# A change to a kernel

A Trainium2 kernel in raw Bass. Each change is traced through the code before it is run; then its result is given, and at the end why.

## The inputs

From the reference program:

~~~python
kernel_name = 'mk_decoder_postln_d1_seqx_r4_a7d312'
~~~

The reference program's inputs, by name, type and shape:

~~~text
x: float32 [16, 128, 256]
ctx_1024: float32 [16, 128, 256]
L0_attn_A: float32 [64, 64]
L0_attn_Bw: float32 [64, 256]
L0_attn_Bb: float32 [64]
L0_attn_Cw: float32 [256, 64]
L0_attn_Cb: float32 [256]
L0_attn_Dw: float32 [256, 256]
L0_attn_Db: float32 [256]
L0_attn_W_ih: float32 [384, 256]
L0_attn_b_ih: float32 [384]
L0_attn_W_hh: float32 [384, 128]
L0_attn_b_hh: float32 [384]
L0_attn_proj_w: float32 [256, 128]
L0_attn_proj_b: float32 [256]
L0_attn_gate_w: float32 [2, 256]
L0_attn_gate_b: float32 [2]
L0_xattn_Wq: float32 [256, 256]
L0_xattn_Wk: float32 [256, 256]
L0_xattn_Wv: float32 [256, 256]
L0_ffn_gate_w: float32 [256, 8]
L0_ffn_gate_b: float32 [8]
L0_ffn_w1: float32 [8, 256, 1024]
L0_ffn_b1: float32 [8, 1024]
L0_ffn_w2: float32 [8, 1024, 256]
L0_ffn_b2: float32 [8, 256]
~~~

## The kernel

This version passes the check below. Parts that the changes do not touch are left out, as marked.

~~~python
from contextlib import ExitStack
import concourse.bass as bass
from concourse import mybir
F32 = mybir.dt.float32
U32 = mybir.dt.uint32
F16 = mybir.dt.float16
BF16 = mybir.dt.bfloat16
ALU = mybir.AluOpType
ACT = mybir.ActivationFunctionType
AX = mybir.AxisListType
B, N, D = 16, 128, 256
SSM, RNN = 64, 128
FF, E = 1024, 8
S = B * N
CAP = int(1.25 * S / E)
CT = -(-CAP // 128)
P = 128
ST = P // B
TILES = S // P
CH = 2 * ST
CHUNKS = N // CH
HD = D // P
FK = FF // P
EPS = 1e-5
Q_UP, K_UP, V_UP = 2.0 ** 7, 2.0 ** 12, 2.0 ** 12
TINY = 1e-24
PAIRS = ((0, 0), (1, 0), (0, 1))
W_UP = 2.0 ** 11
V_STEP = 12
RET_DOWN = 2.0 ** -8
CC = {}
# ... lines 32 to 37 left out
CW = _at
def mk_decoder_kernel(nc, xtok, xT, ctxT, consts, AbE, BwT, CwE, DwT, W_ihT, b_rows, bsel, iota, W_hhT, projT,
                      gateT, gate_b, WqT, WkT, WvT, rgwT, rgb, w1, b1, w2, b2, out):
    x2_d = nc.dram_tensor("x2_d", (S, D), F32, kind="Internal").ap()
    ybuf = nc.dram_tensor("ybuf", (2 * S, D), F32, kind="Internal").ap()
    with ExitStack() as ctx:
        def sb(name, shape, dt=F32):
            return ctx.enter_context(nc.sbuf_tensor(name, shape, dt))
        def sem(name):
            return ctx.enter_context(nc.semaphore(name))
        cst = sb("cst", [P, CW])
        def con(name):
            return cst[:, CC[name][0]:CC[name][1]]
# ... lines 51 to 92 left out
        def view(a, at, *dims):
            w = 1
            for d_ in dims:
                w *= d_
            ap = a[:, at:at + w]
            return ap if len(dims) == 1 else ap.rearrange("p (a b) -> p a b", a=dims[0])
# ... lines 99 to 102 left out
        kp = [sb(f"kp{i}", [P, HD, S], F16) for i in range(2)]
# ... lines 104 to 110 left out
        und = sb("und", [P, 3])
# ... lines 112 to 121 left out
        x1R = sb("x1R", [P, HD, 2 * P])
        tm = sb("tm", [P, 4, 2 * P])
        wsq = tm[:, 0:HD, :]
        qr = sb("qr", [P, HD, 2 * P])
        qp = [sb(f"qp{i}", [P, HD, B, CH], F16) for i in range(2)]
        ret = sb("ret", [P, B, CH])
        rp = [sb(f"rp{i}", [P, B, CH], F16) for i in range(2)]
        sT = sb("sT", [P, HD, 2 * P])
# ... lines 130 to 181 left out
        def quarter(a1, a2, p):
            return a1[:, :, p * FF // 2:(p + 1) * FF // 2] if p < 2 else a2[:, (p - 2) * FK // 2:(p - 1) * FK // 2, :]
# ... lines 184 to 198 left out
        bank = [ctx.enter_context(nc.psum_tensor(f"bank{i}", [P, 512], F32)) for i in range(8)]
        RZ = bank[0:2]
        NS = bank[2:4]
        FB = bank[4]
        QB = bank[5]
        TB = bank[6]
        SC = bank[7]
        NW = 2 * ST * B
# ... lines 207 to 216 left out
        def ev(ap):
            return ap.rearrange("p (c two) -> p c two", two=2)[:, :, 0]
        def od(ap):
            return ap.rearrange("p (c two) -> p c two", two=2)[:, :, 1]
        def h_of(j, s):
            return od(hist[j][:, s * 2 * B:(s + 1) * 2 * B])
        def prev(j, s):
            return (j, s - 1) if s else (1 - j, ST - 1)
        def halves(bk):
            return bk[:, 0:2 * (P + E)].rearrange("p (h c) -> p h c", h=2)[:, :, 0:P]
        xT_d = xT.rearrange("(h p) c -> p h c", p=P)
# ... lines 228 to 232 left out
        def _(sp):
            def load_in(k, j, first=False):
                if not first:
                    sp.wait_ge(q["in_done"], k - 1)
                sp.dma_start(xin_t[j][:], xT_d[:, :, bass.ts(k, P)]).then_inc(q[f"xin{j}"], 16)
            def load_fin(k, j, first=False):
                if not first:
                    sp.wait_ge(q["fuse_b"], k - 1)
                sp.dma_start(xfin_t[j][:], xT_d[:, :, bass.ts(k, P)]).then_inc(q[f"xfin{j}"], 16)
                sp.dma_start(xres[j][:], xtok[bass.ts(k, P), :]).then_inc(q[f"xres{j}"], 16)
# ... lines 243 to 273 left out
            def store_x2(c):
                sp.wait_ge(q["x2_ready"], 2 * c + 3)
                sp.dma_start(x2_d[bass.ds(2 * c * P, 2 * P), :].rearrange("(k p) d -> p k d", p=P), x2[:, bass.ds(2 * c, 2), :]).then_inc(q["x2_st"], 16)
            def inputs(g):
                load_in(2 * g + 2, 0)
                load_fin(2 * g + 2, 0)
                load_in(2 * g + 3, 1)
                load_fin(2 * g + 3, 1)
# ... lines 282 to 307 left out
        def _(pool):
            def rot_k(i):
                pool.wait_ge(q["k_mul"], 4 * (i + 1))
                pool.tensor_tensor(kT[:, 0, bass.ts(i, 512)], ktm[:, 0, :], ktm[:, 1, :], ALU.subtract).then_inc(q["k_rot"], 1)
                pool.tensor_tensor(kT[:, 1, bass.ts(i, 512)], ktm[:, 2, :], ktm[:, 3, :], ALU.add).then_inc(q["k_rot"], 1)
            def rstd(var, eps, out_, ready, done, scratch, n):
                pool.wait_ge(var, n)
                pool.tensor_tensor(scratch[0], scratch[1], epst[:, 0:scratch[0].shape[-1]], ALU.add).then_inc(eps, 1)
                pool.wait_ge(eps, n)
                pool.tensor_tensor(out_, scratch[0], mhalf[:, 0:scratch[0].shape[-1]], ALU.pow).then_inc(done, 1)
            def rstd_1(n):
                rstd(q["var1"], q["eps1"], rs1[:], None, q["rstd1"], (ve1[:], mv1[:, 1:2]), n + 1)
            def rot_q(c):
                for h, op in enumerate((ALU.subtract, ALU.add)):
                    pool.wait_ge(q["qmul_ready"], 2 * c + h + 1)
                    pool.tensor_tensor(qr[:, h, :], tm[:, 2 * h, :], tm[:, 2 * h + 1, :], op).then_inc(q["qr_ready"], 1)
            def q_low(c):
                for h in range(HD):
                    pool.wait_ge(q["qh_ready"], 2 * c + h + 1)
                    pool.tensor_tensor(qp[1][:, h].rearrange("p b t -> p t b"), qr[:, h, :].rearrange("p (t b) -> p t b", b=B),
                                       qp[0][:, h].rearrange("p b t -> p t b"), ALU.subtract).then_inc(q["ql_ready"], 1)
            def ret_low(c):
                pool.wait_ge(q["rh_ready"], c + 1)
                pool.tensor_tensor(rp[1][:], ret[:], rp[0][:], ALU.subtract).then_inc(q["rl_ready"], 1)
            def rstd_2(c):
                rstd(q["var2"], q["eps2"], rs2[:], None, q["rstd2"], (ve2[:], mv2[:, :, 1]), c + 1)
            def iteration(g, A, M):
                if A:
                    rstd_1(2 * g - 2)
                    rstd_1(2 * g - 1)
                if M:
                    ret_low(g - 2)
                if A:
                    rot_q(g - 1)
                if M:
                    rstd_2(g - 2)
                if A:
                    q_low(g - 1)
            pool.memset(ones[:], 1.0).then_inc(q["init_p"], 1)
            pool.memset(mhalf[:], -0.5).then_inc(q["init_p"], 1)
            pool.memset(epst[:], EPS).then_inc(q["init_p"], 1)
            pool.wait_ge(q["init_v"], INIT_V)
            pool.wait_ge(q["init_p"], INIT_P)
            for i in range(8):
                pool.dma_start(ybuf[i * 4 * P:(i + 1) * 4 * P, :].rearrange("(k p) d -> p k d", p=P),
                               zero[:].unsqueeze(1).to_broadcast([P, 4, D])).then_inc(q["zrow"], 16)
            for i in range(4):
                rot_k(i)
            pool.wait_ge(q["nrm_done"], 1)
            pool.tensor_tensor(inv[:], nrm[:], mhalf[:], ALU.pow).then_inc(q["inv_done"], 1)
            iteration(0, False, False)
            iteration(1, True, False)
            with pool.Fori(2, CHUNKS) as g:
                iteration(g, True, True)
            rstd_1(TILES - 2)
            rstd_1(TILES - 1)
            ret_low(CHUNKS - 2)
            rot_q(CHUNKS - 1)
            rstd_2(CHUNKS - 2)
            q_low(CHUNKS - 1)
            ret_low(CHUNKS - 1)
            rstd_2(CHUNKS - 1)
            for j in range(2):
                w = slice(j * TILES, (j + 1) * TILES)
                pool.wait_ge(q["hi1_ready"], j + 1)
                pool.tensor_tensor(hit[:, w, :], hi1[:, w, :], con("tok").unsqueeze(2).to_broadcast([P, TILES, E * CT]),
                                   ALU.mult).then_inc(q["hit_ready"], 1)
            def norms(e):
                pool.wait_ge(q["wnrm_ready"], 2 * e + 2)
                pool.tensor_tensor(winv[e % 2][:], wnrm[e % 2][:], mhalf[:, 0:2], ALU.pow).then_inc(q["winv_ready"], 1)
            norms(0)
            pool.wait_ge(q["x2_st"], 16 * CHUNKS)
            pool.wait_ge(q["gix_ready"], 1)
            def slots(e):
                for c in range(CT):
                    yield c, min(P, CAP - c * P), slice(e * CT + c, e * CT + c + 1)
            def gather(e):
                if e >= 2:
                    pool.wait_ge(q["xtr_ready"], e - 1)
                for c, m, col in slots(e):
                    pool.indirect_dma_start(
                        xe[e % 2][0:m, c, :], None, x2_d[:, :], bass.IndirectOffsetOnAxis(ap=gix[0:m, col], axis=0),
                        bounds_check=S - 1, oob_is_err=False).then_inc(q[f"xe{e % 2}"], 16)
            def scatter(e):
                pool.wait_ge(q["yt_ready"], 2 * e + 2)
                for c, m, col in slots(e):
                    pool.indirect_dma_start(
                        ybuf[:, :], bass.IndirectOffsetOnAxis(ap=six[0:m, col], axis=0), yt[e % 2][0:m, c, :], None,
                        bounds_check=2 * S - 1, oob_is_err=False).then_inc(q[f"yst{e % 2}"], 16)
# ... lines 397 to 408 left out
            def first_choice(c):
                pool.wait_ge(q["c_w"], c + 1)
                if c >= 2:
                    pool.wait_ge(q["c_b"], 2 * c - 3)
                pool.tensor_tensor(ca[2 * c % 4], yg[c][:, 0, :], x2[:, 2 * c, :], ALU.add).then_inc(q["c_even"], 1)
            def rstd_3(c):
                pool.wait_ge(q["var3"], c + 1)
                pool.tensor_tensor(ng3[:, c, :], zero[:, 0:2], mv3[:, c, :, 0], ALU.subtract).then_inc(q["neg3"], 1)
                pool.tensor_tensor(ve3[:], mv3[:, c, :, 1], epst[:, 0:2], ALU.add).then_inc(q["eps3"], 1)
                pool.wait_ge(q["eps3"], c + 1)
                pool.tensor_tensor(rs3[:, c, :], ve3[:], mhalf[:, 0:2], ALU.pow).then_inc(q["pow3"], 1)
                pool.wait_ge(q["neg3"], c + 1)
                pool.wait_ge(q["pow3"], c + 1)
                pool.tensor_tensor(nm3[:, c, :], ng3[:, c, :], rs3[:, c, :], ALU.mult).then_inc(q["rstd3"], 1)
# ... lines 423 to 428 left out
        def _(act):
            def rec(g, j, s):
                t = CH * g + ST * j + s
                act.wait_ge(q["rz_ready"], t + 1)
                nc.scalar.activation(od(rzb[:]), RZ[j][:, s * 2 * B:(s + 1) * 2 * B], ACT.Sigmoid).then_inc(q["r_ready"], 1)
                nc.scalar.activation(sgb[:], RZ[j][0:SSM, NW + s * B:NW + (s + 1) * B], ACT.Sigmoid).then_inc(q["sg_ready"], 1)
                act.wait_ge(q["npre_ready"], t + 1)
                nc.scalar.activation(od(nb[:]), od(ub[:]), ACT.Tanh).then_inc(q["n_ready"], 1)
            def gates(n):
                act.wait_ge(q["fin_ready"], n + 1)
                for i in range(2):
                    nc.scalar.activation(gxs[:, i:i + 1], TB[:, i:i + 1], ACT.Sigmoid, bias=gb[:, i:i + 1]).then_inc(q["gx_ready"], 1)
            def x1T_copy(c):
                act.wait_ge(q["x1tr_ready"], c + 1)
                for h in range(HD):
                    nc.scalar.copy(x1T[:, h, :], TB[:, h * 256:(h + 1) * 256]).then_inc(q["x1T_ready"], 1)
            def x1R_copy(c, first=False):
                act.wait_ge(q["x1T_ready"], 2 * c + 2)
                if not first:
                    act.wait_ge(q["res_ready"], 2 * c)
                nc.scalar.copy(x1R[:], x1T[:]).then_inc(q["x1R_ready"], 1)
            def q_high(c):
                for h in range(HD):
                    act.wait_ge(q["qr_ready"], 2 * c + h + 1)
                    nc.scalar.copy(qp[0][:, h].rearrange("p b t -> p t b"),
                                   qr[:, h, :].rearrange("p (t b) -> p t b", b=B)).then_inc(q["qh_ready"], 1)
            def ret_high(c):
                act.wait_ge(q["ret_ready"], c + 1)
                nc.scalar.copy(rp[0][:], ret[:]).then_inc(q["rh_ready"], 1)
            def w_square(i):
                if i == 0:
                    act.wait_ge(q["w_k"], 16)
                    act.wait_ge(q["w_att"], 32)
                else:
                    act.wait_ge(q["wsqs"], i)
                nc.scalar.activation(wsq, (wq, wk, wv)[i][:], ACT.Square, accum_out=sq[:, i:i + 1]).then_inc(q["wsqs"], 1)
            def v_out(b):
                act.wait_ge(q["v_mm"], b + 1)
                nc.scalar.copy(vt[:, b, :], QB[:, 0:D]).then_inc(q["v_copy"], 1)
            def k_high(i):
                act.wait_ge(q["k_rot"], 8)
                nc.scalar.activation(kp[0][:, i // 4, bass.ts(i % 4, 512)], kT[:, i // 4, bass.ts(i % 4, 512)], ACT.Copy,
                                     scale=scl[:, 1:2]).then_inc(q["kv_hi"], 1)
            def v_high(i):
                act.wait_ge(q["v_copy"], 2 * i + 2)
                nc.scalar.activation(vp[0][:, 2 * i:2 * i + 2, :], vt[:, 2 * i:2 * i + 2, :], ACT.Copy,
                                     scale=scl[:, 2:3]).then_inc(q["kv_hi"], 1)
            def iteration(g, A, M):
                for s in range(CH):
                    rec(g, s // ST, s % ST)
                    if A and s == 1:
# ... lines 480 to 488 left out
                    if A and s == 14:
                        q_high(g - 1)
                    if not A and 8 <= s < 11:
                        w_square(s - 8)
                    if not A and s >= V_STEP:
                        v_out(s - V_STEP)
                    if A and not M:
                        if s + CH - V_STEP < B:
                            v_out(s + CH - V_STEP)
                        if s == 0:
                            act.wait_ge(q["scl_done"], 1)
                        if s < 8:
                            k_high(s)
                        elif s < 12:
                            v_high(2 * s - 16)
                            v_high(2 * s - 15)
            act.wait_ge(q["init_v"], INIT_V)
            act.wait_ge(q["init_p"], INIT_P)
            act.wait_ge(q["w_rec"], 16 * 4)
            iteration(0, False, False)
            iteration(1, True, False)
            with act.Fori(2, CHUNKS) as g:
                iteration(g, True, True)
            gates(TILES - 1)
            ret_high(CHUNKS - 2)
            x1T_copy(CHUNKS - 1)
            x1R_copy(CHUNKS - 1)
            q_high(CHUNKS - 1)
            def squares(e, j, i):
                for p in range(4):
                    if p % 2 == 0:
                        act.wait_ge(q[f"w{p // 2 + 1}l{j}"], 16 * i + 16)
                    src = quarter(w1t[j], w2t[j], p)
                    if p > 1 or not (isinstance(e, int) and e == 0):
                        act.wait_ge(q["wsq_ready"], 5 * e + max(p - 1, 0))
                    nc.scalar.activation(wjunk[p % 2].rearrange("p (a b) -> p a b", a=src.shape[1]), src, ACT.Square,
                                         accum_out=wsum2[j][:, p // 2, p % 2:p % 2 + 1]).then_inc(q["wsq_ready"], 1)
                act.wait_ge(q["wsq_ready"], 5 * e + 3)
                nc.scalar.activation(wjunk[0][:, 0:FK], b1t[:, bass.ds(e * FK, FK)], ACT.Square,
                                     accum_out=wsum2[j][:, 0, 2:3]).then_inc(q["wsq_ready"], 1)
            def w_high(e, j, p):
                if p == 0:
                    act.wait_ge(q["wscl_ready"], 4 * e + 1)
                nc.scalar.activation(quarter(w1p[j][0], w2p[j][0], p), quarter(w1t[j], w2t[j], p), ACT.Copy,
                                     scale=wscl[j][:, p // 2:p // 2 + 1]).then_inc(q["w_hi"], 1)
            def exponentials(part, a, b):
                act.wait_ge(q["rt"], RT_EXP[part])
                nc.scalar.activation(pe_[:, a:b, :], pe_[:, a:b, :], ACT.Exp).then_inc(q["ract"], 1)
            exponentials(0, 0, TILES - 2)
            ret_high(CHUNKS - 1)
            act.wait_ge(q["w_late"], 80)
            squares(0, 0, 0)
            squares(1, 1, 0)
            exponentials(1, TILES - 2, TILES)
            def rows_high(e, j):
                act.wait_ge(q["xtr_ready"], e + 1)
                for h in range(HD):
                    nc.scalar.copy(xp[j][0][:, h, :], bank[h][:, 0:CAP]).then_inc(q["xhi_ready"], 1)
            def hidden(e, j, f):
                act.wait_ge(q["h_mm"], FK * e + f + 1)
                if f == 0:
                    act.wait_ge(q["wscl_ready"], 4 * e + 4)
                if f >= 4:
                    act.wait_ge(q["h_lo"], FK * e + f - 3)
                nc.scalar.activation(h32[:, f % 4, :], bank[2 + f % 4][:, 0:CAP], ACT.Relu,
                                     bias=b1s[j][:, f:f + 1]).then_inc(q["h32_ready"], 1)
            def expert(i, j):
                e = 2 * i + j
                last = isinstance(e, int) and e == E - 1
                for f in range(FK):
# ... lines 559 to 580 left out
            def weighted(c):
                act.wait_ge(q[f"yl{c}"], 32)
                nc.scalar.activation(yg[c][:, 0, :], yg[c][:, 0, :], ACT.Copy, scale=wt[:, 0, 2 * c:2 * c + 1]).then_inc(q["c_w"], 1)
# ... lines 584 to 596 left out
        def _(pe):
            def mm(out_, lhsT, rhs, start=True, stop=True):
                return nc.tensor.matmul(out_, lhsT, rhs, start=start, stop=stop, skip_group_check=True)
            def in_a(n, j):
                pe.wait_ge(q[f"xin{j}"], 16 * ((n - j) // 2 + 1) if isinstance(n, int) else 8 * n + (16 - 8 * j))
                mm(RZ[j][:, 0:NW], bzq[:, 0:RNN], bst[:, 0:NW], True, False)
                mm(NS[j][:, 0:NW], bzq[:, 0:RNN], bst[:, NW:2 * NW], True, False)
                in_half(j, 0)
            def in_half(j, h):
                for i in range(3):
                    if i < 2:
                        o = RZ[j][:, 0:NW].rearrange("p (s i b) -> p i s b", i=2, b=B)[:, i]
                    else:
                        o = NS[j][:, 0:NW].rearrange("p (s b two) -> p two s b", two=2, b=B)[:, 1]
                    mm(o, wih[:, h, i * RNN:(i + 1) * RNN], xin_t[j][:, h, :].rearrange("p (s b) -> p s b", b=B), False, False)
                return mm(RZ[j][0:SSM, NW:NW + P], bw[:, h, :], xin_t[j][:, h, :], False, False)
            def in_b(j):
                in_half(j, 1).then_inc(q["in_done"], 1)
            def rec(g, j, s):
                t = CH * g + ST * j + s
                pj, ps = prev(j, s)
                rz = [RZ[j][:, s * 32 + i * 16:s * 32 + (i + 1) * 16] for i in range(2)]
                hn = ev(NS[j][:, s * 32:s * 32 + 32])
                def parts(i, h, n):
                    for k in range(n):
                        last = mm((rz + [hn])[i], whp[k][:, i * RNN:(i + 1) * RNN], h, False, False)
                    return last
                pe.wait_ge(q["hs_done"], t + 1)
                mm(RZ[j][0:SSM, NW + s * B:NW + (s + 1) * B], at_w[:], hsb[pj][:, ps * B:(ps + 1) * B], False, False)
                pe.wait_ge(q["h1_done"], t + 1)
                parts(0, od(h1[:]), 3)
# ... lines 628 to 633 left out
            def fin_a(n, j):
                pe.wait_ge(q[f"xfin{j}"], 16 * ((n - j) // 2 + 1) if isinstance(n, int) else 8 * n + (16 - 8 * j))
                if not isinstance(n, int) or n >= 1:
                    pe.wait_ge(q["fuse_b"], n)
                mm(FB[:, 0:D], hsb[j][:], cwe[:], True, False)
                mm(FB[:, 0:D], xfin_t[j][:, 0, :], dw[:, 0, :], False, False)
                mm(FB[:, D:2 * D], ones16[:], bzq[:, RNN:RNN + D], False, False)
            def fin_b(n, j):
                mm(FB[:, 0:D], xfin_t[j][:, 1, :], dw[:, 1, :], False, True)
                mm(FB[:, D:2 * D], od(hist[j][:]), pw[:], False, True)
                for h in range(HD):
                    last = mm(TB[:, 0:2], xfin_t[j][:, h, :], gw[:, h, :], h == 0, h == 1)
                last.then_inc(q["fin_ready"], 1)
            def x1_tr(c):
                pe.wait_ge(q["x1_ready"], 2 * c + 2)
                for j in range(2):
                    for h in range(HD):
                        last = nc.tensor.transpose(TB[:, h * 256 + j * P:h * 256 + (j + 1) * P], x1[j][:, h * P:(h + 1) * P], ident)
                last.then_inc(q["x1tr_ready"], 1)
            def q_proj(c, o):
                if o == 0:
                    pe.wait_ge(q["x1T_ready"], 2 * c + 2)
                for h in range(HD):
                    last = mm(TB[:, o * 256:(o + 1) * 256], wq[:, h, o * P:(o + 1) * P], x1T[:, h, :], h == 0, h == 1)
                if o == 1:
                    last.then_inc(q["q_ready"], 1)
            def scores(c, part):
                if part == 0:
                    pe.wait_ge(q["x2_ready"], 2 * c + 1)
                    pe.wait_ge(q["ql_ready"], 2 * c + 2)
                for b in range(part * B // 2, (part + 1) * B // 2):
                    for i, (x, y, h) in enumerate((x, y, h) for x, y in PAIRS for h in range(HD)):
                        last = mm(SC[:, b * CH:(b + 1) * CH], kp[x][:, h, b * N:(b + 1) * N], qp[y][:, h, b, :], i == 0, i == 5)
                if part == 1:
                    last.then_inc(q["sc_ready"], 1)
            def mix(c, part):
                if part == 0:
                    pe.wait_ge(q["rl_ready"], c + 1)
                for b in range(part * B // 2, (part + 1) * B // 2):
                    for h in range(HD):
                        for i, (x, y) in enumerate(PAIRS):
                            last = mm(QB[:, h * 256:(h + 1) * 256].rearrange("p (t b) -> p t b", b=B)[:, :, b],
                                      vp[x][:, b, h * P:(h + 1) * P], rp[y][:, b, :], i == 0, i == 2)
                if part == 1:
                    last.then_inc(q["pv_ready"], 1)
            def back(c):
                pe.wait_ge(q["res_ready"], 2 * c + 2)
                for j, bk in enumerate((QB, SC)):
                    for h in range(HD):
                        last = mm(bk[:, h * P:h * P + P + E], sT[:, h, j * P:(j + 1) * P], rgi[:, h, :], h == 0, h == 1)
                last.then_inc(q["back_ready"], 1)
            def k_mm(u):
                i, o = u // 2, u % 2
                pe.wait_ge(q[f"ctx_load{i}"], 16)
                if i >= 1:
                    pe.wait_ge(q["k_mul"], 4 * i - 2 + 2 * o)
                for h in range(HD):
                    last = mm((QB, SC)[o][:], wk[:, h, o * P:(o + 1) * P], ctxb[:, h, bass.ts(i, 512)], h == 0, h == 1)
                last.then_inc(q["k_mm"], 1)
            def v_mm(b):
                if b == 0:
                    pe.wait_ge(q["k_mul"], 16)
                else:
                    pe.wait_ge(q["v_copy"], b)
                for h in range(HD):
                    last = mm(QB[:, 0:D], ctxb[:, h, b * N:(b + 1) * N], wv[:, h, :], h == 0, h == 1)
                last.then_inc(q["v_mm"], 1)
            def sums():
                pe.wait_ge(q["wsqs"], 3)
                pe.wait_ge(q["cstat"], 2)
                pe.wait_ge(q["w_late"], 80)
                mm(SC[:, 0:4], ones[:], sq[:, 0:4], True, False)
                mm(SC[:, 3:4], ones[:], sq[:, 4:5], False, True)
                for h in range(HD):
                    last = mm(SC[:, 8:8 + E], ones[:], rgw[:, h, :], h == 0, h == 1)
                last.then_inc(q["nsum"], 1)
            def iteration(g, A, M, has_next):
                for s in range(CH):
                    rec(g, s // ST, s % ST)
                    if A and s == 0:
# ... lines 714 to 755 left out
                    elif not M:
                        if s + CH - V_STEP < B:
                            v_mm(s + CH - V_STEP)
                        if s == 15:
                            pe.wait_ge(q["kv_lo"], 16)
# ... lines 761 to 766 left out
            in_b(0)
            pe.wait_ge(q["wsplit"], 4)
            iteration(0, False, False, True)
            iteration(1, True, False, True)
            with pe.Fori(2, CHUNKS - 1) as g:
                iteration(g, True, True, True)
            iteration(CHUNKS - 1, True, True, False)
            c = CHUNKS - 1
            pe.wait_ge(q["hs_done"], N + 1)
            pe.wait_ge(q["h2_done"], N + 1)
            fin_a(TILES - 1, 1)
            pe.wait_ge(q["gx_ready"], 2 * TILES - 2)
            fin_b(TILES - 1, 1)
            scores(c - 1, 0)
            scores(c - 1, 1)
            pe.wait_ge(q["gx_ready"], 2 * TILES)
            x1_tr(c)
            mix(c - 1, 0)
            mix(c - 1, 1)
            q_proj(c, 0)
            q_proj(c, 1)
            back(c - 1)
            scores(c, 0)
            scores(c, 1)
            mix(c, 0)
            mix(c, 1)
            back(c)
            pe.wait_ge(q["rt"], RT_CUM)
            flat = [x[:].rearrange("p e k -> p (e k)") for x in (pre, msk, suf)]
            for i, name in enumerate(("le", "diag", "lt")):
                last = mm(bank[0][:, 0:E * TILES], con(name), flat[i], i == 0, i == 2)
            last.then_inc(q["rmm"], 1)
            def norms(e, j, bk=1):
                pe.wait_ge(q["wsq_ready"], 5 * e + 5)
                mm(bank[bk][:, 384:390], ones[:], wsum2[j][:].rearrange("p w k -> p (w k)")).then_inc(q["wnsum"], 1)
            norms(0, 0, 6)
            ps = bank[1]
            for n in range(2 * TILES):
                if n % TILES == 0:
                    pe.wait_ge(q["hit_ready"], n // TILES + 1)
                if n % 8 == 0:
                    pe.wait_ge(q["ix_ready"], n // 8 + 1)
                mm(ps[:, 0:E * CT], lo1[:, n, :], hit[:, n, :], n == 0, False)
                if n >= TILES:
                    last = mm(ps[:, 64:64 + E * CT], lo1[:, n, :], hi1[:, n, :], False, n == 2 * TILES - 1)
            last.then_inc(q["imm"], 1)
            def rows_T(e, j, i, free=True):
                pe.wait_ge(q[f"xe{j}"], 16 * CT * (i + 1))
                if free:
                    pe.wait_ge(q["yt_ready"], 2 * e - 4)
                if not (isinstance(e, int) and e == 0):
                    pe.wait_ge(q["wnrm_ready"], 2 * e + 1)
                for c in range(CT):
                    m = min(P, CAP - c * P)
                    for h in range(HD):
                        last = nc.tensor.transpose(bank[h][:, c * P:c * P + m], xe[j][0:m, c, h * P:(h + 1) * P], ident[0:m, 0:m])
                last.then_inc(q["xtr_ready"], 1)
            def hidden(e, j, f):
                if f >= 4:
                    pe.wait_ge(q["h32_ready"], FK * e + f - 3)
                if f % 4 == 0:
                    pe.wait_ge(q["w_lo"], 4 * e + f // 4 + 1)
                for h in range(HD):
                    for n, (a, b) in enumerate(PAIRS):
                        last = mm(bank[2 + f % 4][:, 0:CAP], w1p[j][a][:, h, f * P:(f + 1) * P], xp[j][b][:, h, :],
                                  h == n == 0, h == 1 and n == 2)
                last.then_inc(q["h_mm"], 1)
            def results_T(e):
                pe.wait_ge(q["yT_ready"], 2 * e + 2)
                for c in range(CT):
                    m = min(P, CAP - c * P)
                    for h in range(HD):
                        w = c * D + h * P
                        last = nc.tensor.transpose(bank[w // 512][0:m, w % 512:w % 512 + P], yT[:, h, c * P:c * P + m], ident)
                last.then_inc(q["ytr_ready"], 1)
# ... lines 842 to 881 left out
        def _(dve):
            def rec(g, j, s):
# ... lines 884 to 886 left out
                dve.wait_ge(q["r_ready"], t + 1)
                nc.vector.tensor_tensor_scan(ub[:], rzb[:, 0:2 * B], NS[j][:, s * 32:s * 32 + 32], 0.0,
                                             ALU.mult, ALU.add).then_inc(q["npre_ready"], 1)
                nc.vector.tensor_scalar(ev(mb[:]), od(rzb[:, 2 * B:4 * B]), -1.0, 1.0, ALU.mult, ALU.add)
# ... lines 891 to 898 left out
                dve.wait_ge(q["hist_done"], t + 1)
                nc.vector.tensor_tensor(h2[:], h_of(j, s), od(h1[:]), ALU.subtract).then_inc(q["h2_done"], 1)
            def fuse(n, j, part):
                if part == 0:
                    dve.wait_ge(q["gx_ready"], 2 * n + 2)
                    dve.wait_ge(q[f"xres{j}"], 16 * ((n - j) // 2 + 1) if isinstance(n, int) else 8 * n + (16 - 8 * j))
                    nc.vector.scalar_tensor_tensor(s1a[:], FB[:, 0:D], gxs[:, 0:1], xres[j][:], ALU.mult, ALU.add).then_inc(q["fuse_a"], 1)
                else:
                    dve.wait_ge(q["fuse_a"], n + 1)
                    nc.vector.scalar_tensor_tensor(s1b[:], FB[:, D:2 * D], gxs[:, 1:2], s1a[:], ALU.mult, ALU.add).then_inc(q["fuse_b"], 1)
            def stats_1(n):
                dve.wait_ge(q["fuse_b"], n + 1)
                nc.vector.bn_stats(st1[:], s1b[:]).then_inc(q["stat1"], 1)
                dve.wait_ge(q["init_v"], INIT_V)
                dve.wait_ge(q["stat1"], n + 1)
                nc.vector.bn_aggr(mv1[:], st1[:]).then_inc(q["var1"], 1)
            def norm_1(n, j):
                dve.wait_ge(q["rstd1"], n + 1)
                nc.vector.tensor_scalar(x1[j][:], s1b[:], mv1[:, 0:1], rs1[:], ALU.subtract, ALU.mult).then_inc(q["x1_ready"], 1)
            def rotate(c, h):
                dve.wait_ge(q["q_ready"], c + 1)
                for i, (half, w) in enumerate(((0, 0), (1, 1)) if h == 0 else ((1, 0), (0, 1))):
                    tab = cq[:, bass.ds(c * CH + w * N, CH)].unsqueeze(2).to_broadcast([P, CH, B])
                    last = nc.vector.tensor_tensor(tm[:, 2 * h + i, :].rearrange("p (t b) -> p t b", b=B),
                                                   TB[:, half * 256:(half + 1) * 256].rearrange("p (t b) -> p t b", b=B), tab, ALU.mult)
                last.then_inc(q["qmul_ready"], 1)
            def decay(c):
                dve.wait_ge(q["sc_ready"], c + 1)
                m = con("mask")[:, bass.ts(c, CH)].unsqueeze(1).to_broadcast([P, B, CH])
                nc.vector.tensor_tensor(ret[:], SC[:, 0:B * CH].rearrange("p (b t) -> p b t", t=CH), m,
                                        ALU.mult).then_inc(q["ret_ready"], 1)
            def residual(c, h):
                if h == 0:
                    dve.wait_ge(q["x1R_ready"], c + 1)
                    dve.wait_ge(q["pv_ready"], c + 1)
                nc.vector.scalar_tensor_tensor(sT[:, h, :], QB[:, h * 256:(h + 1) * 256], und[:, 2:3], x1R[:, h, :],
                                               ALU.mult, ALU.add).then_inc(q["res_ready"], 1)
            def stats_2(c):
                dve.wait_ge(q["back_ready"], c + 1)
                for i, bk in enumerate((QB, SC)):
                    for h in range(HD):
                        last = nc.vector.bn_stats(st2[:, i, h, :], halves(bk)[:, h, :])
                last.then_inc(q["stat2"], 1)
            def var_2(c):
                dve.wait_ge(q["init_v"], INIT_V)
                dve.wait_ge(q["stat2"], c + 1)
                for i in range(2):
                    last = nc.vector.bn_aggr(mv2[:, i, :], st2[:, i, :, :])
                last.then_inc(q["var2"], 1)
            def logits(c, j):
                if j == 0:
                    dve.wait_ge(q["rstd2"], c + 1)
                bk = (QB, SC)[j]
                nc.vector.scalar_tensor_tensor(lg[:, bass.ds(2 * c + j, 1), :].rearrange("p o e -> p (o e)"), bk[:, P:P + E], rs2[:, j:j + 1],
                                               rgbt[:], ALU.mult, ALU.add).then_inc(q["lg_ready"], 1)
            def norm_2(c, j):
                bk = (QB, SC)[j]
                nc.vector.tensor_scalar(x2[:, bass.ds(2 * c + j, 1), :].rearrange("p o (h d) -> p (o h) d", h=HD), halves(bk), mv2[:, j, 0:1],
                                        rs2[:, j:j + 1], ALU.subtract, ALU.mult).then_inc(q["x2_ready"], 1)
            def k_rotate(u):
                i, o = u // 2, u % 2
                if u == 0:
                    dve.wait_ge(q["c_load"], 16)
                dve.wait_ge(q["k_mm"], u + 1)
                if i >= 1:
                    dve.wait_ge(q["k_rot"], 2 * i)
                for n, name in ((0, "cosk"), (3, "sink")) if o == 0 else ((2, "cosk"), (1, "sink")):
                    nc.vector.tensor_tensor(ktm[:, n, :].rearrange("p (b t) -> p b t", t=N),
                                            (QB, SC)[o][:].rearrange("p (b t) -> p b t", t=N),
                                            con(name).unsqueeze(1).to_broadcast([P, 4, N]), ALU.mult).then_inc(q["k_mul"], 1)
            def c_max(i):
                dve.wait_ge(q[f"ctx_load{i}"], 16)
                nc.vector.tensor_reduce(cmx[:, i * HD:(i + 1) * HD], ctxb[:, :, bass.ts(i, 512)], AX.X, ALU.max,
                                        apply_absolute_value=True).then_inc(q["cmax"], 1)
            def c_square():
                dve.wait_ge(q["cmax"], 4)
                nc.vector.tensor_reduce(cm1[:], cmx[:, 0:4 * HD].rearrange("p (i h) -> p h i", h=HD), AX.X, ALU.max).then_inc(q["cstat"], 1)
                dve.wait_ge(q["cstat"], 1)
                nc.vector.tensor_tensor(sq[:, 3:3 + HD], cm1[:], cm1[:], ALU.mult).then_inc(q["cstat"], 1)
            def norms():
                dve.wait_ge(q["nsum"], 1)
                for h in range(HD):
                    nc.vector.scalar_tensor_tensor(rgi[:, h, (1 - h) * P:(1 - h) * P + E], SC[:, 8:8 + E], -1.0 / D, rgw[:, h, :], ALU.mult, ALU.add)
                    last = nc.vector.tensor_copy(rgi[:, h, h * E:h * E + P], ident)
                last.then_inc(q["gcent"], 1)
                nc.vector.tensor_scalar(nrm[:], SC[:, 0:4], TINY, None, ALU.max).then_inc(q["nrm_done"], 1)
            def scales():
                dve.wait_ge(q["inv_done"], 1)
                nc.vector.tensor_scalar(scl[:, 0:1], inv[:, 0:1], Q_UP, None, ALU.mult)
                nc.vector.tensor_scalar(scl[:, 1:3], inv[:, 1:3], inv[:, 3:4], K_UP, ALU.mult, ALU.mult).then_inc(q["scl_done"], 1)
                dve.wait_ge(q["scl_done"], 1)
                nc.vector.tensor_scalar(cq[:], cst[:, CC["cosq"][0]:CC["sinq"][1]], scl[:, 0:1], None, ALU.mult).then_inc(q["scl_done"], 1)
                nc.vector.tensor_scalar(und[:, 0:1], scl[:, 0:1], scl[:, 1:2], scl[:, 2:3], ALU.mult, ALU.mult).then_inc(q["scl_done"], 1)
                dve.wait_ge(q["scl_done"], 3)
                nc.vector.reciprocal(und[:, 1:2], und[:, 0:1]).then_inc(q["scl_done"], 1)
                dve.wait_ge(q["scl_done"], 4)
                nc.vector.tensor_scalar(und[:, 2:3], und[:, 1:2], 1.0 / RET_DOWN, None, ALU.mult).then_inc(q["scl_done"], 1)
            def k_low(i):
                dve.wait_ge(q["kv_hi"], i + 1)
                w = bass.ts(i % 4, 512)
                nc.vector.scalar_tensor_tensor(kp[1][:, i // 4, w], kT[:, i // 4, w], scl[:, 1:2], kp[0][:, i // 4, w],
                                               ALU.mult, ALU.subtract).then_inc(q["kv_lo"], 1)
            def v_low(i):
                dve.wait_ge(q["kv_hi"], 8 + i + 1)
                w = slice(2 * i, 2 * i + 2)
                nc.vector.scalar_tensor_tensor(vp[1][:, w, :], vt[:, w, :], scl[:, 2:3], vp[0][:, w, :],
                                               ALU.mult, ALU.subtract).then_inc(q["kv_lo"], 1)
            def iteration(g, A, M):
                for s in range(CH):
# ... lines 1008 to 1069 left out
            dve.wait_ge(q["bsplit"], 1)
            nc.vector.tensor_tensor(bzr, bz[:], bzp[:], ALU.subtract).then_inc(q["bsplit"], 1)
            dve.wait_ge(q["wsplit"], 1)
            nc.vector.tensor_tensor(whr, whh[:], whp[0][:], ALU.subtract).then_inc(q["wsplit"], 1)
            dve.wait_ge(q["bsplit"], 2)
            nc.vector.tensor_copy(bzq[0:32, :], bzp[0:32, :])
            nc.vector.tensor_copy(bzq[32:64, :], bzr[32:64, :])
            nc.vector.tensor_copy(bzq[64:96, :], bzr[64:96, :]).then_inc(q["bsplit"], 1)
            dve.wait_ge(q["bsplit"], 3)
            nc.vector.tensor_tensor(bzq[64:96, :], bzr[64:96, :], bzq[64:96, :], ALU.subtract).then_inc(q["bsplit"], 1)
            dve.wait_ge(q["wsplit"], 2)
            nc.vector.tensor_copy(whp[1][:], whr).then_inc(q["wsplit"], 1)
            dve.wait_ge(q["wsplit"], 3)
            nc.vector.tensor_tensor(whp[2][:], whr, whp[1][:], ALU.subtract).then_inc(q["wsplit"], 1)
            dve.wait_ge(q["init_p"], INIT_P)
            nc.vector.memset(h1[:], 0.0).then_inc(q["h1_done"], 1)
            nc.vector.memset(h2[:], 0.0).then_inc(q["h2_done"], 1)
            nc.vector.memset(mb[:], 0.0).then_inc(q["hs_done"], 1)
            nc.vector.memset(st2[:], 0.0).then_inc(q["x2_ready"], 1)
            iteration(0, False, False)
            iteration(1, True, False)
            with dve.Fori(2, CHUNKS) as g:
                iteration(g, True, True)
            n, c = TILES - 1, CHUNKS - 1
            stats_1(n - 1)
            norm_1(n - 1, 0)
            fuse(n, 1, 0)
            fuse(n, 1, 1)
            decay(c - 1)
            stats_1(n)
            norm_1(n, 1)
            residual(c - 1, 0)
            residual(c - 1, 1)
            rotate(c, 0)
            rotate(c, 1)
            stats_2(c - 1)
            var_2(c - 1)
            for j in range(2):
                logits(c - 1, j)
                norm_2(c - 1, j)
            step = [0]
            def then(ins):
                step[0] += 1
                ins.then_inc(q["rt"], 1)
                dve.wait_ge(q["rt"], step[0])
            def soften(a, b, part):
                def bk(ap):
                    return ap.unsqueeze(2).to_broadcast([P, b - a, E])
                t = slice(a, b)
                dve.wait_ge(q["lg_ready"], b)
                then(nc.vector.tensor_reduce(mx[:, t], lg[:, t, :], AX.X, ALU.max))
                then(nc.vector.tensor_tensor(pe_[:, t, :], lg[:, t, :], bk(mx[:, t]), ALU.subtract))
                assert step[0] == RT_EXP[part], step[0]
                dve.wait_ge(q["ract"], part + 1)
                then(nc.vector.tensor_reduce(mx[:, t], pe_[:, t, :], AX.X, ALU.add))
                then(nc.vector.reciprocal(mx[:, t], mx[:, t]))
                then(nc.vector.tensor_tensor(pe_[:, t, :], pe_[:, t, :], bk(mx[:, t]), ALU.mult))
            def choose(a, b):
                for k in range(a, b):
                    last = nc.vector.max(top[:, k, :], pe_[:, k, :])
                then(last)
                for k in range(a, b):
                    last = nc.vector.max_index(topi[:, k, :], top[:, k, :], pe_[:, k, :])
                then(last)
            soften(0, TILES - 2, 0)
            decay(c)
            choose(0, TILES - 2)
            residual(c, 0)
            residual(c, 1)
            stats_2(c)
            var_2(c)
            logits(c, 0)
            logits(c, 1)
            soften(TILES - 2, TILES, 1)
            choose(TILES - 2, TILES)
            then(nc.vector.tensor_copy(topf[:], topi[:, :, 0:2]))
            for j in range(2):
                last = nc.vector.tensor_tensor(oh[j][:], topf[:, :, j].unsqueeze(1).to_broadcast([P, E, TILES]),
                                               con("iota").unsqueeze(2).to_broadcast([P, E, TILES]), ALU.is_equal)
            then(last)
            then(nc.vector.tensor_tensor(msk[:], oh[0][:], oh[1][:], ALU.add))
            then(nc.vector.tensor_tensor_scan(cum[:].rearrange("p e k -> p (e k)"), con("keep"), msk[:].rearrange("p e k -> p (e k)"),
                                              0.0, ALU.mult, ALU.add))
            nc.vector.tensor_tensor(pre[:], cum[:], msk[:], ALU.subtract)
            then(nc.vector.tensor_tensor(suf[:], cum[:, :, TILES - 1:TILES].to_broadcast([P, E, TILES]), cum[:], ALU.subtract))
            assert step[0] == RT_CUM, step[0]
            norm_2(c, 0)
            norm_2(c, 1)
            dve.wait_ge(q["rmm"], 1)
            R = bank[0][:, 0:E * TILES].rearrange("p (e k) -> p e k", k=TILES)
# ... lines 1160 to 1170 left out
            then(nc.vector.tensor_copy(lo[:], slu[:]))
            nc.vector.tensor_tensor(hi[:], slf[:], lo[:], ALU.subtract).then_inc(q["hi_ready"], 1)
            dve.wait_ge(q["hi_ready"], 1)
            for j in range(2):
# ... lines 1175 to 1178 left out
            for n in range(0, 2 * TILES, 8):
                nc.vector.tensor_tensor(lo1[:, n:n + 8, :], flat_lo[:, n:n + 8].unsqueeze(2).to_broadcast([P, 8, P]),
                                        iota16[:, 0:P].unsqueeze(1).to_broadcast([P, 8, P]), ALU.is_equal).then_inc(q["ix_ready"], 1)
            def norms(e, j, bk=1):
                dve.wait_ge(q["wnsum"], e + 1)
                nc.vector.tensor_reduce(wtot[j][:], bank[bk][:, 384:390].rearrange("p (w k) -> p w k", w=2), AX.X, ALU.add).then_inc(q["wnrm_ready"], 1)
                dve.wait_ge(q["wnrm_ready"], 2 * e + 1)
                nc.vector.tensor_scalar(wnrm[j][:], wtot[j][:], TINY, None, ALU.max).then_inc(q["wnrm_ready"], 1)
            def scales(e, j):
                dve.wait_ge(q["winv_ready"], e + 1)
                nc.vector.tensor_scalar(wscl[j][:], winv[j][:], W_UP, None, ALU.mult).then_inc(q["wscl_ready"], 1)
                dve.wait_ge(q["wscl_ready"], 4 * e + 1)
                nc.vector.tensor_scalar(b1s[j][:], b1t[:, bass.ds(e * FK, FK)], wscl[j][:, 0:1], None, ALU.mult).then_inc(q["wscl_ready"], 1)
                nc.vector.tensor_tensor(wprod[j][:], wscl[j][:, 0:1], wscl[j][:, 1:2], ALU.mult).then_inc(q["wscl_ready"], 1)
                dve.wait_ge(q["wscl_ready"], 4 * e + 3)
                nc.vector.reciprocal(wund[j][:], wprod[j][:]).then_inc(q["wscl_ready"], 1)
            def w_low(e, j, p):
                dve.wait_ge(q["w_hi"], 4 * e + p + 1)
                nc.vector.scalar_tensor_tensor(quarter(w1p[j][1], w2p[j][1], p), quarter(w1t[j], w2t[j], p), wscl[j][:, p // 2:p // 2 + 1],
                                               quarter(w1p[j][0], w2p[j][0], p), ALU.mult, ALU.subtract).then_inc(q["w_lo"], 1)
            norms(0, 0, 6)
            dve.wait_ge(q["imm"], 1)
# ... lines 1201 to 1213 left out
            def rows_low(e, j):
                for h in range(HD):
                    dve.wait_ge(q["xhi_ready"], 2 * e + h + 1)
                    nc.vector.tensor_tensor(xp[j][1][:, h, :], bank[h][:, 0:CAP], xp[j][0][:, h, :], ALU.subtract).then_inc(q["xlo_ready"], 1)
            def h_high(e, f):
                dve.wait_ge(q["h32_ready"], FK * e + f + 1)
                nc.vector.tensor_copy(hp[0][:, f, :], h32[:, f % 4, :]).then_inc(q["h_hi"], 1)
            def h_low(e, f):
                dve.wait_ge(q["h_hi"], FK * e + f + 1)
                nc.vector.tensor_tensor(hp[1][:, f, :], h32[:, f % 4, :], hp[0][:, f, :], ALU.subtract).then_inc(q["h_lo"], 1)
            def results(e, j, stored):
                dve.wait_ge(q["ytr_ready"], e + 1)
                if stored is not None:
                    dve.wait_ge(q[f"yst{j}"], stored)
                nc.vector.tensor_copy(yt[j][:, 0:2, :], bank[0][:].rearrange("p (c d) -> p c d", c=2)).then_inc(q["yt_ready"], 1)
                nc.vector.tensor_copy(yt[j][0:CAP - 2 * P, 2, :], bank[1][0:CAP - 2 * P, 0:D]).then_inc(q["yt_ready"], 1)
# ... lines 1230 to 1263 left out
            for c in range(CHUNKS):
# ... lines 1265 to 1267 left out
                for i in range(2):
                    k = 2 * c + i
                    dve.wait_ge(q["c_odd" if i else "c_even"], c + 1)
                    if c >= 2:
                        dve.wait_ge(q["o_ready"], c - 1)
# ... lines 1273 to 1282 left out
INIT_V, INIT_P = 10, 3
RT_EXP = (2, 9)
RT_CUM = 19
def _constants():
# ... lines 1287 to 1289 left out
    def put(name, a):
        c[:a.shape[0], CC[name][0]:CC[name][1]] = a
# ... lines 1292 to 1308 left out
    put("slot0", np.tile(np.repeat(np.arange(E) * CT * P - 1.0, TILES), (P, 1)))
    put("keep", np.tile(np.tile((np.arange(TILES) > 0).astype(f), E), (P, 1)))
    put("iota", np.tile(np.arange(E, dtype=f), (P, 1)))
    put("tok", np.arange(TILES)[None, :] * P + np.arange(P)[:, None] + 1.0)
    return c
def _bias_selection():
    import numpy as np
    sel = np.zeros((3, 32, 512), np.float16)
    rz = sel[:, :, 0:256].reshape(3, 32, ST, 2, B)
    rz[:, 0, :, 0], rz[:, 3, :, 0], rz[:, 1, :, 1], rz[:, 4, :, 1] = 1, 1, 1, 1
    hn = sel[:, :, 256:].reshape(3, 32, ST, B, 2)
    hn[:, 5, :, :, 0], hn[:, 2, :, :, 1] = 1, 1
    return sel.reshape(3 * 32, 512)
def kernel(**inputs):
# ... lines 1323 to 1331 left out
    arrays = {
# ... lines 1333 to 1343 left out
        "iota": np.tile(np.concatenate([np.arange(P), np.arange(E * CT) * P]).astype(np.float16), (P, 1)),
# ... lines 1345 to 1360 left out
    for name, v in arrays.items():
        v = np.ascontiguousarray(v)
        feeds[f"in_{name}"] = v
        args.append(nc.dram_tensor(f"in_{name}", v.shape, mybir.dt.from_np(v.dtype), kind="ExternalInput").ap())
    args.append(nc.dram_tensor("out_tok", (S, D), F32, kind="ExternalOutput").ap())
# ... lines 1366 to 1370 left out
~~~

## The check

Each version is built for the chip and then run in the instruction-level simulator with its race detector on. The run must end, and the outputs must be finite and agree with the reference within bounds. A version can fail by a data race, a semaphore race, a deadlock, NaN or inf, wrong values, a read of memory that it has not written, or a refusal by the build. The simulator fills memory that was never written with NaN and refuses most reads of bytes that still belong to an earlier tile.

## Change 1, to the kernel above

~~~diff
--- before.py
+++ after.py
@@ -364,8 +364,6 @@
             ret_low(CHUNKS - 2)
             rot_q(CHUNKS - 1)
             rstd_2(CHUNKS - 2)
-            q_low(CHUNKS - 1)
-            ret_low(CHUNKS - 1)
             rstd_2(CHUNKS - 1)
             for j in range(2):
                 w = slice(j * TILES, (j + 1) * TILES)
@@ -512,8 +510,8 @@
             gates(TILES - 1)
             ret_high(CHUNKS - 2)
             x1T_copy(CHUNKS - 1)
+            q_high(CHUNKS - 1)
             x1R_copy(CHUNKS - 1)
-            q_high(CHUNKS - 1)
             def squares(e, j, i):
                 for p in range(4):
                     if p % 2 == 0:
@@ -534,9 +532,9 @@
             def exponentials(part, a, b):
                 act.wait_ge(q["rt"], RT_EXP[part])
                 nc.scalar.activation(pe_[:, a:b, :], pe_[:, a:b, :], ACT.Exp).then_inc(q["ract"], 1)
-            exponentials(0, 0, TILES - 2)
             ret_high(CHUNKS - 1)
             act.wait_ge(q["w_late"], 80)
+            exponentials(0, 0, TILES - 2)
             squares(0, 0, 0)
             squares(1, 1, 0)
             exponentials(1, TILES - 2, TILES)
@@ -657,22 +655,25 @@
                     last = mm(TB[:, o * 256:(o + 1) * 256], wq[:, h, o * P:(o + 1) * P], x1T[:, h, :], h == 0, h == 1)
                 if o == 1:
                     last.then_inc(q["q_ready"], 1)
-            def scores(c, part):
+            def scores(c, part, drain=False):
+                bk = NS[0] if drain else SC
+                if part == 0 and not drain:
+                    pe.wait_ge(q["x2_ready"], 2 * c + 1)
                 if part == 0:
-                    pe.wait_ge(q["x2_ready"], 2 * c + 1)
                     pe.wait_ge(q["ql_ready"], 2 * c + 2)
                 for b in range(part * B // 2, (part + 1) * B // 2):
                     for i, (x, y, h) in enumerate((x, y, h) for x, y in PAIRS for h in range(HD)):
-                        last = mm(SC[:, b * CH:(b + 1) * CH], kp[x][:, h, b * N:(b + 1) * N], qp[y][:, h, b, :], i == 0, i == 5)
+                        last = mm(bk[:, b * CH:(b + 1) * CH], kp[x][:, h, b * N:(b + 1) * N], qp[y][:, h, b, :], i == 0, i == 5)
                 if part == 1:
                     last.then_inc(q["sc_ready"], 1)
-            def mix(c, part):
+            def mix(c, part, drain=False):
+                bk = NS[1] if drain else QB
                 if part == 0:
                     pe.wait_ge(q["rl_ready"], c + 1)
                 for b in range(part * B // 2, (part + 1) * B // 2):
                     for h in range(HD):
                         for i, (x, y) in enumerate(PAIRS):
-                            last = mm(QB[:, h * 256:(h + 1) * 256].rearrange("p (t b) -> p t b", b=B)[:, :, b],
+                            last = mm(bk[:, h * 256:(h + 1) * 256].rearrange("p (t b) -> p t b", b=B)[:, :, b],
                                       vp[x][:, b, h * P:(h + 1) * P], rp[y][:, b, :], i == 0, i == 2)
                 if part == 1:
                     last.then_inc(q["pv_ready"], 1)
@@ -782,14 +783,15 @@
             pe.wait_ge(q["gx_ready"], 2 * TILES)
             x1_tr(c)
             mix(c - 1, 0)
-            mix(c - 1, 1)
             q_proj(c, 0)
             q_proj(c, 1)
+            mix(c - 1, 1)
+            scores(c, 0, True)
+            scores(c, 1, True)
             back(c - 1)
-            scores(c, 0)
-            scores(c, 1)
-            mix(c, 0)
-            mix(c, 1)
+            mix(c, 0, True)
+            mix(c, 1, True)
+            pe.wait_ge(q["x2_ready"], 2 * c + 1)
             back(c)
             pe.wait_ge(q["rt"], RT_CUM)
             flat = [x[:].rearrange("p e k -> p (e k)") for x in (pre, msk, suf)]
@@ -922,16 +924,24 @@
                     last = nc.vector.tensor_tensor(tm[:, 2 * h + i, :].rearrange("p (t b) -> p t b", b=B),
                                                    TB[:, half * 256:(half + 1) * 256].rearrange("p (t b) -> p t b", b=B), tab, ALU.mult)
                 last.then_inc(q["qmul_ready"], 1)
-            def decay(c):
+            def q_low(c):
+                for h in range(HD):
+                    dve.wait_ge(q["qh_ready"], 2 * c + h + 1)
+                    nc.vector.tensor_tensor(qp[1][:, h].rearrange("p b t -> p t b"), qr[:, h, :].rearrange("p (t b) -> p t b", b=B),
+                                            qp[0][:, h].rearrange("p b t -> p t b"), ALU.subtract).then_inc(q["ql_ready"], 1)
+            def ret_low(c):
+                dve.wait_ge(q["rh_ready"], c + 1)
+                nc.vector.tensor_tensor(rp[1][:], ret[:], rp[0][:], ALU.subtract).then_inc(q["rl_ready"], 1)
+            def decay(c, bk=SC):
                 dve.wait_ge(q["sc_ready"], c + 1)
                 m = con("mask")[:, bass.ts(c, CH)].unsqueeze(1).to_broadcast([P, B, CH])
-                nc.vector.tensor_tensor(ret[:], SC[:, 0:B * CH].rearrange("p (b t) -> p b t", t=CH), m,
+                nc.vector.tensor_tensor(ret[:], bk[:, 0:B * CH].rearrange("p (b t) -> p b t", t=CH), m,
                                         ALU.mult).then_inc(q["ret_ready"], 1)
-            def residual(c, h):
+            def residual(c, h, bk=QB):
                 if h == 0:
                     dve.wait_ge(q["x1R_ready"], c + 1)
                     dve.wait_ge(q["pv_ready"], c + 1)
-                nc.vector.scalar_tensor_tensor(sT[:, h, :], QB[:, h * 256:(h + 1) * 256], und[:, 2:3], x1R[:, h, :],
+                nc.vector.scalar_tensor_tensor(sT[:, h, :], bk[:, h * 256:(h + 1) * 256], und[:, 2:3], x1R[:, h, :],
                                                ALU.mult, ALU.add).then_inc(q["res_ready"], 1)
             def stats_2(c):
                 dve.wait_ge(q["back_ready"], c + 1)
@@ -1098,15 +1108,11 @@
             decay(c - 1)
             stats_1(n)
             norm_1(n, 1)
+            rotate(c, 0)
+            rotate(c, 1)
+            q_low(c)
             residual(c - 1, 0)
             residual(c - 1, 1)
-            rotate(c, 0)
-            rotate(c, 1)
-            stats_2(c - 1)
-            var_2(c - 1)
-            for j in range(2):
-                logits(c - 1, j)
-                norm_2(c - 1, j)
             step = [0]
             def then(ins):
                 step[0] += 1
@@ -1131,11 +1137,17 @@
                 for k in range(a, b):
                     last = nc.vector.max_index(topi[:, k, :], top[:, k, :], pe_[:, k, :])
                 then(last)
+            decay(c, NS[0])
+            ret_low(c)
+            stats_2(c - 1)
+            var_2(c - 1)
+            for j in range(2):
+                logits(c - 1, j)
+                norm_2(c - 1, j)
             soften(0, TILES - 2, 0)
-            decay(c)
+            residual(c, 0, NS[1])
+            residual(c, 1, NS[1])
             choose(0, TILES - 2)
-            residual(c, 0)
-            residual(c, 1)
             stats_2(c)
             var_2(c)
             logits(c, 0)
~~~

### Trace

1. Diff by hunk.
 - Pool tail: `q_low(CHUNKS - 1)` and `ret_low(CHUNKS - 1)` are dropped; they wait on qh_ready and rh_ready, and increment ql_ready and rl_ready.
 - ACT tail: `q_high(CHUNKS - 1)` moves before `x1R_copy(CHUNKS - 1)`. `exponentials(0, ...)` moves behind `ret_high(CHUNKS - 1)` and the w_late wait.
 - PE functions: `scores` and `mix` gain `drain`, which targets NS[0] (bank 2) and NS[1] (bank 3). A draining `scores` skips the x2_ready wait.
 - PE tail: `q_proj` sits between the halves of `mix(c - 1)`. `scores(c)` precedes `back(c - 1)`, and an x2_ready wait stands before `back(c)`.
 - DVE functions: `q_low` and `ret_low` are added; `decay` and `residual` take a bank.
 - DVE tail: rotate, q_low, residual(c-1), decay(c), ret_low, stats_2(c-1) through norm_2(c-1), soften, residual(c), choose.

2. Numbers: S = 2048, TILES = 16, CHUNKS = 8, CH = 16, so c = 7. Shapes are unchanged. Scores fill columns 0:256 and mix fills 0:512 fp32, one 2 KiB bank.

3. Can the new order deadlock before q_low(7)?
 - DVE `decay(6)` waits sc_ready 7, given by PE `scores(6, 1)`. It increments ret_ready to 7.
 - ACT `ret_high(6)` follows, then Pool `ret_low(6)` raises rl_ready to 7, which `mix(6, 0)` waits on.
 - `x1_tr(7)` needs x1_ready 16 from `norm_1(15, 1)`, which is ahead of `rotate`. ACT `x1T_copy(7)` then gives x1T_ready 16 to `q_proj(7, 0)`.
 - q_ready 8 releases `rotate(7, ...)`; Pool `rot_q(7)` raises qr_ready to 16; ACT `q_high(7)` raises qh_ready to 16; DVE `q_low(7)` raises ql_ready to 16.
 - `x1R_copy(7)` waits res_ready 14, which `residual(6, 1)` gives after q_low. With q_high now in front of x1R_copy, ACT does not block the chain.

4. Does the remainder progress?
 - `residual(6, 0)` waits pv_ready 7. `mix(6, 1)` stands after q_proj and before scores(7), so it does not depend on q_low.
 - `scores(7)` waits ql_ready 2*7+2 = 16, met. sc_ready 8 releases `decay(7, NS[0])`.
 - ret_ready 8 releases `ret_high(7)`, which follows x1R_copy (res_ready 14 met). rh_ready 8 releases DVE `ret_low(7)`, and rl_ready 8 releases `mix(7, 0, True)`.
 - Before that mix, `back(6)` waits res_ready 14, met. back_ready 7 starts stats_2(6). Pool `rstd_2(6)` stands directly after rot_q(7), so rstd2 reaches 7.
 - x2_ready is 1 from the st2 memset plus 2 per chunk: after norm_2(6) it is 15 = 2*7+1, the wait before `back(7)`.
 - `soften(0, 14, 0)` waits lg_ready 14, met by logits(6, 1). It needs ract 1, and `exponentials(0, ...)` waits rt 2, which soften raises first.
 - ACT's w_late 80 is the value that PE `sums()` already waited on early. Pool's last `rstd_2(7)` waits var2 8 from DVE var_2(7), after residual(7). No cycle appears.

5. Are banks 2 and 3 still in use by the recurrence? The DVE reader is `tensor_tensor_scan(ub[:], ..., NS[j]...)`. It feeds npre_ready, then Tanh, then the step's h1/h2 work. PE waits `q["h2_done"], N + 1` before the tail, and h2 of step 127 follows its scan. Some `rec` lines are left out, but the printed tail of rec puts `h2_done` last on DVE. The last recurrence matmuls are earlier on PE, whose matmuls complete in order.

6. Could old written-bits corrupt the new groups in banks 2 and 3? The recurrence leaves them accumulating with stop False. Each new group begins with `i == 0` as start, which by the Trainium skill's PSUM page clears the bits of the bank over the written quadrants and overwrites. Groups run one after another, so a later clear touches only finished data. The split of mix(6) around q_proj concerns QB against TB and interrupts no open group.

7. Who else touches these banks at the same time?
 - `decay(7)` reads bank 2 while PE writes QB and SC in back(6).
 - stats_2(6), logits and norm_2 read QB and SC while mix(7) writes bank 3. `back(7)`, the next QB/SC writer, is held by x2_ready 15.
 - residual(6) reads QB while scores(7) writes bank 2; back(6) waits for res_ready 14.
 - SC's reader decay(6) is ordered before back(6) through rl_ready 7.
 - `rotate` reads TB after q_ready, and PE does not return to TB until `norms(0, 0, 6)`, behind rt 19.
 - Expert and routing matmuls on banks 0 to 5 also come after rt 19, which DVE reaches past both drain reads.

8. Do the SBUF buffers survive the new overlap?
 - qp[0] and qp[1] were last read by scores(6), in front of x1_tr(7) on PE; q_high(7) and q_low(7) lie behind q_ready 8.
 - qr is written by Pool; DVE reads it after qh_ready, which ACT raises after qr_ready, so the order carries through.
 - ret: Pool's ret_low(6) reads it before rl_ready 7, then mix(6), pv_ready 7 and residual(6), then decay(7) writes.
 - rp[0] and rp[1]: mix(6, 1) precedes scores(7), whose sc_ready 8 leads to ret_high(7) and ret_low(7).
 - sT: residual(7) waits pv_ready 8, raised after back(6) on the same PE queue.
 - x1R: the copy waits res_ready 14, and residual(7) waits x1R_ready 8.

9. ql_ready and rl_ready now have two incrementing engines. Can a wait be met by the wrong one? Pool's ql_ready reaches 14 before scores(6), and DVE's next increments lie behind decay(6), which waited on that scores. Pool's rl_ready 7 precedes mix(6), pv_ready 7 and residual(6), all before DVE ret_low(7). Both handovers are ordered.

10. Legality: DVE subtracts fp16 from fp32 in SBUF into fp16, both inputs starting at partition 0, with the access patterns Pool used. `residual` and `decay` keep one PSUM input each, within the VectorE limit that the Trainium skill's PSUM page gives. `SC` and `QB` exist before the defaults bind. No `then` is added before the asserts, so RT_EXP and RT_CUM hold. The fp16 splits compute the same differences.

11. Left-out lines: buffer aliases and SP's weight-load waits are not printed. Last uses of qp, kp, vp and rp still precede sc_ready 8 and pv_ready 8, and `squares` still follows ret_high(7) and exponentials(0).

12. Weighing: no fault was followed to a failure. The riskiest new access is scores(7) and mix(7) writing the recurrence banks, closed by `pe.wait_ge(q["h2_done"], N + 1)`. The riskiest reuse after it is back(7), closed by `pe.wait_ge(q["x2_ready"], 2 * c + 1)`. The forecast is a pass, with small doubt from unseen aliases.

Verdict before the run: it passes the check (chance of passing: 90 in 100).

### Result

The version passed the check.

## Why change 1 passed

A near version deadlocked:

~~~text
DeadlockException: Deadlock detected!
simulate(): machine quiescent with 53 timeline(s) still parked — deadlock:
  core 0 I-1045: parked on SemWait { wait: SyncWait { sync_type: semaphore, id: 170, ant_name: Some("res_ready"), wait_mode: sem_ge_imm, wait_value: Some(14), wait_reg: None }, receive_overhead_ns: 8 }
  core 0 I-170: parked on SemWait { wait: SyncWait { sync_type: semaphore, id: 177, ant_name: Some("x2_ready"), wait_mode: sem_ge_imm, wait_value: Some(15), wait_reg: None }, receive_overhead_ns: 0 }
[cut]
~~~

From that version to this one:

~~~diff
--- before.py
+++ after.py
@@ -511,6 +511,6 @@
             ret_high(CHUNKS - 2)
             x1T_copy(CHUNKS - 1)
+            q_high(CHUNKS - 1)
             x1R_copy(CHUNKS - 1)
-            q_high(CHUNKS - 1)
             def squares(e, j, i):
                 for p in range(4):
~~~

Most fragile is the new loop between ACT and DVE. DVE now runs `q_low(c)` ahead of `residual(c - 1, 0)` and `residual(c - 1, 1)`. With c = 7, `q_low` waits for qh_ready 15 and 16, which only ACT's `q_high(7)` gives. `x1R_copy(7)` waits `q["res_ready"], 2 * c` = 14, which `residual(6, 1)` gives. ACT must therefore issue `q_high(CHUNKS - 1)` before `x1R_copy(CHUNKS - 1)`, as this version does.

The near version had them reversed. ACT stopped at res_ready 14, DVE stopped in `q_low(7)` on qh_ready, and `residual(6)` never ran. The message shows a wait for res_ready 14: likely `x1R_copy(7)`, since PE would stop in `scores(7)` on ql_ready 16 before it reached `back(6)`, whose wait is also 14. The parked x2_ready 15 is likely SP's `store_x2(6)`, a downstream victim.

In the passing kernel the same ACT order was harmless: DVE ran both residuals before `rotate`, and Pool did `q_low`. The deciding rule comes from the code and the message: each queue stops at its unmet wait, so no cycle may run through queue order and semaphores. Bank reuse is separately closed by `pe.wait_ge(q["h2_done"], N + 1)` and x2_ready 15 before `back(c)`.

The trace in hindsight. The forecast was right. Step 3 decided it: it followed qr_ready 16, `q_high(7)`, qh_ready 16 and `q_low(7)`, and stated that `q_high` in front of `x1R_copy` keeps ACT from blocking the chain. The near version's deadlock is that very cycle. Recounted: res_ready 14, qh_ready 16, ql_ready 16, x2_ready 15. Step 11 rested on left-out aliases and SP lines, and step 5 partly on left-out `rec` lines. The pass settles both doubts for the simulator only; a chip run of this version is not run.

To carry over. When work moves to another engine's queue in a drain sequence, recheck the order of the partner queue: here, once DVE ran `q_low` before `residual`, ACT had to issue `q_high` before the copy that waits on `residual`.
